# A change to a kernel

A Trainium2 kernel in Tile for eight cores. Each change is traced through the code before it is run; then its result is given, and at the end why.

## The reference

~~~python
import numpy as np
import jax
import jax.numpy as jnp
def _softmax(x, axis=-1):
    return jax.nn.softmax(x, axis=axis)
def _gelu(x):
    return jax.nn.gelu(x, approximate=True)
def _silu(x):
    return jax.nn.silu(x)
def _sigmoid(x):
    return jax.nn.sigmoid(x)
def _layernorm(x, axis=-1, eps=1e-05):
    m = jnp.mean(x, axis=axis, keepdims=True)
    v = jnp.var(x, axis=axis, keepdims=True)
    return (x - m) / jnp.sqrt(v + eps)
def _scatter_add(tgt, idx, src, axis=0):
    return tgt.at[idx].add(src)
def _segment_sum(src, seg, n):
    return jax.ops.segment_sum(src, seg, n)
kernel_name = 'mk_xattn_ffn_d1_seqx_r8_f5614c'
def setup_float32(seed: int=0):
    np.random.seed(seed)
    _w = jnp.asarray
    def _rec_inputs():
        import jax
        import jax.numpy as jnp
        _rk = jax.random.key(0)
        x = -0.0003929 + 0.9999 * jax.random.normal(jax.random.fold_in(_rk, 1), (4, 256, 256), jnp.float32)
        _lenS = 256 - jax.random.randint(jax.random.fold_in(_rk, 7), (4,), 0, max(1, 256 // 4) + 1, jnp.int32)
        _lenS2 = 256 - jax.random.randint(jax.random.fold_in(_rk, 8), (4,), 0, max(1, 256 // 4) + 1, jnp.int32)
        _ctx_2048P = jax.random.normal(jax.random.fold_in(_rk, 11), (4, 16, 256), jnp.float32)
        _ctx_2048c = jax.random.dirichlet(jax.random.fold_in(_rk, 511), 0.3 * jnp.ones((16,), jnp.float32), (4, 256))
        _ctx_2048t = jnp.einsum('bsk,bkd->bsd', _ctx_2048c, _ctx_2048P)
        _ctx_2048t = _ctx_2048t * jax.lax.rsqrt(jnp.mean(jnp.square(_ctx_2048t)) + 1e-12) * 0.953939
        ctx_2048 = -0.000514642 + 1.00011 * (_ctx_2048t + 0.3 * jax.random.normal(jax.random.fold_in(_rk, 611), (4, 256, 256), jnp.float32))
        return (x, ctx_2048)
    x, ctx_2048 = _rec_inputs()
    def _L0_xattn_setup():
        import jax, jax.numpy as jnp
        import numpy as np
        DIM = 256
        NHEADS = 32
        HEAD_DIM = DIM // NHEADS
        EPS = 1e-06
        def _rmsnorm(t):
            return t * jax.lax.rsqrt(jnp.mean(t * t, axis=-1, keepdims=True) + EPS)
        key = jax.random.key(0)
        kx, kc, kq, kk, kv = jax.random.split(key, 5)
        x = jax.random.normal(kx, (2, 512, DIM), dtype=jnp.float32)
        context = jax.random.normal(kc, (2, 64, DIM), dtype=jnp.float32)
        std = 0.02
        Wq = jax.random.normal(kq, (DIM, DIM), dtype=jnp.float32) * std
        Wk = jax.random.normal(kk, (DIM, DIM), dtype=jnp.float32) * std
        Wv = jax.random.normal(kv, (DIM, DIM), dtype=jnp.float32) * std
        return {'x': x, 'context': context, 'Wq': Wq, 'Wk': Wk, 'Wv': Wv}
    _L0_xattn_all = _L0_xattn_setup()
    _L0_xattn_in = {k: v for k, v in _L0_xattn_all.items() if k in ('Wq', 'Wk', 'Wv')}
    del _L0_xattn_all
    def _L0_ffn_setup():
        import jax, jax.numpy as jnp
        import numpy as np
        B, S, H = (2, 256, 256)
        I = 512
        E = 8
        TOP_K = 4
        key = jax.random.key(0)
        k0, k1, k2, k3, k4 = jax.random.split(key, 5)
        scale = 0.02
        return {'hidden_states': jax.random.normal(k0, (B, S, H), dtype=jnp.float32), 'router_w': jax.random.normal(k1, (H, E), dtype=jnp.float32) * scale, 'w1': jax.random.normal(k2, (E, H, I), dtype=jnp.float32) * scale, 'w2': jax.random.normal(k3, (E, I, I), dtype=jnp.float32) * scale, 'w3': jax.random.normal(k4, (E, I, H), dtype=jnp.float32) * scale}
    _L0_ffn_all = _L0_ffn_setup()
    _L0_ffn_in = {k: v for k, v in _L0_ffn_all.items() if k in ('router_w', 'w1', 'w2', 'w3')}
    del _L0_ffn_all
    return {'x': x, 'ctx_2048': ctx_2048, 'L0_xattn_Wq': _L0_xattn_in['Wq'], 'L0_xattn_Wk': _L0_xattn_in['Wk'], 'L0_xattn_Wv': _L0_xattn_in['Wv'], 'L0_ffn_router_w': _L0_ffn_in['router_w'], 'L0_ffn_w1': _L0_ffn_in['w1'], 'L0_ffn_w2': _L0_ffn_in['w2'], 'L0_ffn_w3': _L0_ffn_in['w3']}
def reference_float32(x, ctx_2048, L0_xattn_Wq, L0_xattn_Wk, L0_xattn_Wv, L0_ffn_router_w, L0_ffn_w1, L0_ffn_w2, L0_ffn_w3):
    import jax
    import jax.numpy as jnp
    def _L0_xattn_ref(x, context, Wq, Wk, Wv):
        import jax, jax.numpy as jnp
        import numpy as np
        DIM = 256
        NHEADS = 32
        HEAD_DIM = DIM // NHEADS
        EPS = 1e-06
        def _rmsnorm(t):
            return t * jax.lax.rsqrt(jnp.mean(t * t, axis=-1, keepdims=True) + EPS)
        b, n, _ = x.shape
        m = context.shape[1]
        q = x @ Wq.T
        k_raw = context @ Wk.T
        v_raw = context @ Wv.T
        q = q.reshape(b, n, NHEADS, HEAD_DIM).transpose(0, 2, 1, 3)
        kv = jnp.concatenate([k_raw, v_raw], axis=-1)
        kv = kv.reshape(b, m, NHEADS, HEAD_DIM, 2)
        k = kv[..., 0].transpose(0, 2, 1, 3)
        v = kv[..., 1].transpose(0, 2, 1, 3)
        q = _rmsnorm(q)
        k = _rmsnorm(k)
        scale = HEAD_DIM ** (-0.5)
        scores = jnp.einsum('bhnd,bhmd->bhnm', q, k) * scale
        attn = jax.nn.softmax(scores, axis=-1)
        out = jnp.einsum('bhnm,bhmd->bhnd', attn, v)
        return out.transpose(0, 2, 1, 3).reshape(b, n, NHEADS * HEAD_DIM)
    def _L0_ffn_ref(hidden_states, router_w, w1, w2, w3):
        import jax, jax.numpy as jnp
        import numpy as np
        B, S, H = (2, 256, 256)
        I = 512
        E = 8
        TOP_K = 4
        b, s, h = hidden_states.shape
        x = hidden_states.reshape(-1, h)
        T = x.shape[0]
        router_logits = x @ router_w
        router_probs = jax.nn.softmax(router_logits, axis=-1)
        top_k_probs, top_k_idx = jax.lax.top_k(router_probs, TOP_K)
        top_k_probs = top_k_probs / jnp.sum(top_k_probs, axis=-1, keepdims=True)
        gates = jnp.zeros((T, E), dtype=x.dtype)
        gates = gates.at[jnp.arange(T)[:, None], top_k_idx].add(top_k_probs)
        h1 = jax.nn.silu(jnp.einsum('th,ehi->eti', x, w1))
        h2 = jax.nn.silu(jnp.einsum('eti,eij->etj', h1, w2))
        out_e = jnp.einsum('etj,ejh->eth', h2, w3)
        out = jnp.einsum('eth,te->th', out_e, gates)
        return out.reshape(b, s, h)
    x = x + _L0_xattn_ref(_layernorm(x, axis=-1), ctx_2048, L0_xattn_Wq, L0_xattn_Wk, L0_xattn_Wv)
    x = x + _L0_ffn_ref(_layernorm(x, axis=-1), L0_ffn_router_w, L0_ffn_w1, L0_ffn_w2, L0_ffn_w3)
    return x
_drawn_inputs = setup_float32
def setup_float32(seed=0):
    import zlib
    import numpy as np
    out = dict(_drawn_inputs(seed))
    spreads = {}
    factors = {'L0_ffn_router_w': 8.0, 'L0_ffn_w1': 6.723, 'L0_ffn_w2': 6.649, 'L0_ffn_w3': 6.636}
    for name, (base, spread) in spreads.items():
        noise = np.random.default_rng([zlib.crc32(name.encode()), seed]).standard_normal(out[name].shape)
        drawn = base * np.exp(spread * noise) if base else spread * noise
        out[name] = jnp.asarray(drawn.astype(out[name].dtype))
    for name, factor in factors.items():
        out[name] = (out[name] * factor).astype(out[name].dtype)
    return out
def setup_inputs():
    return {k: jnp.asarray(v).astype(jnp.bfloat16) for k, v in setup_float32(0).items()}
def reference(**inputs):
    out = reference_float32(**{k: v.astype(jnp.float32) for k, v in inputs.items()})
    return jax.tree.map(lambda v: v.astype(jnp.bfloat16), out)
~~~

## The kernel

This version passes the check below.

~~~python
import concourse.bass as bass
import concourse.tile as tile
from concourse import libnrt, mybir
from contextlib import ExitStack
F32 = mybir.dt.float32
BF16 = mybir.dt.bfloat16
AF = mybir.ActivationFunctionType
ALU = mybir.AluOpType
AX = mybir.AxisListType
ET = mybir.EngineType
def input_shard_spec():
    return {
        "x": (("core_a", "core_b"), "hbm", None),
        "ctx_2048": (("core_a", "core_b"), None, None),
    }
def kernel(tc, ins, outs):
    nc = tc.nc
    out = outs[0]
    x_d, ctx_d = ins["x"], ins["ctx_2048"]
    wq_d, wk_d, wv_d = ins["L0_xattn_Wq"], ins["L0_xattn_Wk"], ins["L0_xattn_Wv"]
    rw_d = ins["L0_ffn_router_w"]
    w1_d, w2_d, w3_d = ins["L0_ffn_w1"], ins["L0_ffn_w2"], ins["L0_ffn_w3"]
    E = 8
    S = lambda i: slice(i * 128, (i + 1) * 128)
    with ExitStack() as st:
        cp = st.enter_context(tc.tile_pool(name="const", bufs=1))
        wp = st.enter_context(tc.tile_pool(name="work", bufs=2))
        psS = st.enter_context(tc.tile_pool(name="psS", bufs=2, space=bass.MemoryType.PSUM))
        psW = st.enter_context(tc.tile_pool(name="psW", bufs=3, space=bass.MemoryType.PSUM))
        psD = st.enter_context(tc.tile_pool(name="psD", bufs=1, space=bass.MemoryType.PSUM))
        st.enter_context(tc.manual_schedule(engines={ET.PE, ET.Activation, ET.DVE, ET.SP, ET.Pool}))
        x_s = cp.tile([128, 256], BF16, name="x_s")
        ctx_s = cp.tile([128, 2, 256], BF16, name="ctx_s")
        wk_s = cp.tile([128, 2, 256], BF16, name="wk_s")
        wq_s = cp.tile([128, 2, 256], BF16, name="wq_s")
        wvT = cp.tile([128, 2, 256], BF16, name="wvT")
        rw_s = cp.tile([128, 2, 8], BF16, name="rw_s")
        nc.sync.dma_start(out=x_s[:], in_=x_d[0, :, :])
        nc.sync.dma_start(out=ctx_s[:], in_=ctx_d[0, :, :].rearrange("(c p) d -> p c d", p=128))
        nc.sync.dma_start(out=wk_s[:], in_=wk_d[:, :].rearrange("(p s) d -> p s d", s=2))
        nc.sync.dma_start(out=wq_s[:], in_=wq_d[:, :].rearrange("(c p) d -> p c d", p=128))
        nc.sync.dma_start_transpose(out=wvT[:], in_=wv_d[:, :])
        nc.sync.dma_start(out=rw_s[:], in_=rw_d[:, :].rearrange("(c p) e -> p c e", p=128))
        w1_s = [cp.tile([128, 2, 512], BF16, name=f"w1_{e}") for e in range(E)]
        w2_s = [cp.tile([128, 4, 512], BF16, name=f"w2_{e}") for e in range(E)]
        w3_s = [cp.tile([128, 4, 256], BF16, name=f"w3_{e}") for e in range(E)]
        w_sb, w_dr = {1: w1_s, 2: w2_s, 3: w3_s}, {1: w1_d, 2: w2_d, 3: w3_d}
        for k, e in ([(1, e) for e in range(6)] + [(2, e) for e in range(4)] + [(2, 4), (1, 6), (1, 7), (2, 5), (3, 0), (2, 6), (3, 1), (2, 7)]
                     + [(3, e) for e in range(2, 8)]):
            nc.sync.dma_start(out=w_sb[k][e][:], in_=w_dr[k][e, :, :].rearrange("(c p) i -> p c i", p=128))
        nc.scalar.preload_act_table_set("natural_log_exp_and_others")
        warm = cp.tile([128, 512], BF16, name="warm")
        ones_b = cp.tile([128, 128], BF16, name="ones_b")
        eps6 = cp.tile([128, 1], F32, name="eps6")
        ident = cp.tile([128, 128], BF16, name="ident")
        b0 = cp.tile([128, 16, 8], BF16, name="b0")
        blk = cp.tile([128, 16, 8], BF16, name="blk")
        nc.vector.memset(ones_b[:], 1.0)
        nc.vector.memset(warm[:], 0.0)
        nc.vector.memset(eps6[:], 1e-6)
        eps_hi = 1.046875 * 2.0 ** -20
        epsr = cp.tile([64, 256], BF16, name="epsr")
        nc.gpsimd.memset(epsr[0:32, :], eps_hi / 32)
        nc.gpsimd.memset(epsr[32:64, :], (1e-6 - eps_hi) / 32)
        nc.gpsimd.memset(b0[:], 0.125)
        nc.gpsimd.affine_select(b0[:], b0[:], pattern=[[-8, 16], [0, 8]], compare_op=ALU.is_ge, fill=0.0, base=0, channel_multiplier=1)
        nc.gpsimd.affine_select(blk[:], b0[:], pattern=[[8, 16], [0, 8]], compare_op=ALU.is_ge, fill=0.0, base=7, channel_multiplier=-1)
        nc.gpsimd.affine_select(ident[:], ones_b[:], pattern=[[-1, 128]], compare_op=ALU.is_equal, fill=0.0, base=0, channel_multiplier=1)
        mask = cp.tile([128, 8, 64], BF16, name="mask")
        blk8 = cp.tile([128, 8, 1], BF16, name="blk8")
        nc.vector.tensor_tensor(blk8[:], blk[:, 0:8, 0:1], blk[:, 8:16, 0:1], op=ALU.add)
        nc.vector.tensor_scalar(mask[:], blk8[:].to_broadcast([128, 8, 64]), 8.0, None, op0=ALU.mult)
        ebase = cp.tile([128, 8], F32, name="ebase")
        every = cp.tile([128, 7, 256], BF16, name="every")
        mhalf = cp.tile([128, 1], F32, name="mhalf")
        vaug = cp.tile([128, 2, 34, 9], BF16, name="vaug")
        def keep_warm(n, cols=128, where=(psD, "d")):
            wps = where[0].tile([128, 512], F32, tag=where[1], name="wps")
            for _ in range(n):
                nc.tensor.matmul(wps[:, 0:cols], lhsT=warm[:, 0:128], rhs=warm[:, 0:cols], start=True, stop=True)
        def tposes(dst, blocks, eng, ps=None):
            n = len(blocks[0])
            if ps is None:
                ps = psW.tile([128, 2, n * 128], BF16, tag="w", name="ps_t")
            for ic in range(2):
                for oc in range(n):
                    nc.tensor.transpose(ps[:, ic, S(oc)], blocks[ic][oc], ident[:])
            if eng == "v":
                nc.vector.tensor_copy(dst, ps[:])
            else:
                nc.scalar.copy(dst, ps[:])
        wqT = cp.tile([128, 2, 256], BF16, name="wqT")
        xcT = cp.tile([128, 2, 128], BF16, name="xcT")
        stt = wp.tile([128, 6], F32, name="st_a")
        mv = wp.tile([128, 2], F32, name="mv_a")
        xc = wp.tile([128, 256], BF16, name="xc")
        ev = wp.tile([128, 1], F32, name="ev")
        evd = cp.tile([128, 128], BF16, name="evd")
        ctxT = cp.tile([128, 2, 256], BF16, name="ctxT")
        wkTe = cp.tile([128, 2, 128], BF16, name="wkTe")
        wkTo = cp.tile([128, 2, 128], BF16, name="wkTo")
        nc.gpsimd.memset(vaug[:, :, 0:32, 8:9], 1.0)
        nc.gpsimd.memset(vaug[:, :, 32:34, :], 0.0)
        nc.gpsimd.memset(ebase[:], 2.718281828459045)
        nc.gpsimd.memset(mhalf[:], -0.5)
        p_s = [cp.tile([128, 17, 64], BF16, name=f"p_s{k}") for k in range(3)]
        for k in range(3):
            nc.gpsimd.memset(p_s[k][:, 16, :], 0.0)
        both = cp.tile([128, 128], BF16, name="both")
        attb = [cp.tile([128, 8, 2, 8], BF16, name=f"attb{k}") for k in range(2)]
        for k in range(2):
            nc.gpsimd.memset(attb[k][:], 0.0)
        nc.gpsimd.memset(every[:], 0.0)
        keep_warm(19)
        nc.vector.bn_stats(stt[:], x_s[:])
        nc.vector.bn_aggr(mv[:], stt[:])
        nc.vector.tensor_scalar(xc[:], x_s[:], mv[:, 0:1], None, op0=ALU.subtract)
        tposes(ctxT[:], [[ctx_s[:, oc, S(ic)] for oc in range(2)] for ic in range(2)], "v")
        tposes(wkTe[:], [[wk_s[:, 0, S(ic)]] for ic in range(2)], "a")
        tposes(xcT[:], [[xc[:, S(ic)]] for ic in range(2)], "v")
        tposes(wqT[:, :, S(0)], [[wq_s[:, 0, S(ic)]] for ic in range(2)], "a", psD.tile([128, 2, 128], BF16, tag="d", name="wq_ps"))
        nc.vector.tensor_scalar(ev[:], mv[:, 1:2], 1e-5, 1e-6, op0=ALU.add, op1=ALU.mult)
        nc.vector.tensor_scalar(evd[:], ident[:], ev[:, 0:1], None, op0=ALU.mult)
        kT_ps = [psS.tile([128, 256], F32, tag="s", name="kT_ps")[:], None]
        tposes(wqT[:, :, S(1)], [[wq_s[:, 1, S(ic)]] for ic in range(2)], "v", psS.tile([128, 2, 128], BF16, tag="s", name="wq_ps"))
        blk2 = blk[:].rearrange("p a b -> p (a b)")
        qT_ps = [None, None]
        kT = cp.tile([128, 2, 256], BF16, name="kT")
        qn = [None, None]
        qT_ps[0] = psS.tile([128, 128], F32, tag="s", name="qT_ps")[:]
        def rows(t, ic, s):
            return t[:, ic, :].rearrange("p (o s) -> p s o", s=2)[:, s, :]
        def qproj(oc):
            if oc == 1:
                qT_ps[1] = psW.tile([128, 128], F32, tag="w", name="qT_ps")[:]
            for ic in range(2):
                nc.tensor.matmul(qT_ps[oc], lhsT=wqT[:, ic, S(oc)], rhs=xcT[:, ic, :], start=ic == 0, stop=ic == 1)
        def kproj(oc):
            if oc == 1:
                kT_ps[1] = psD.tile([128, 256], F32, tag="d", name="kT_ps")[:]
            for ic in range(2):
                nc.tensor.matmul(kT_ps[oc], lhsT=(wkTe[:, ic, :], rows(wvT, ic, 0))[oc], rhs=ctxT[:, ic, :], start=ic == 0, stop=ic == 1)
        def square(ps, n):
            sq = wp.tile([128, n], BF16, name="sq", bufs=4)
            nc.scalar.activation(sq[:], ps, AF.Square)
            return sq
        def meansq(sq, n, q, ps=None):
            ms = psW.tile([128, n], F32, tag="w", name="ms") if ps is None else ps
            nc.tensor.matmul(ms[:], lhsT=blk2, rhs=sq[:], start=True, stop=not q)
            if q:
                nc.tensor.matmul(ms[:], lhsT=ones_b[:], rhs=evd[:], start=False, stop=True)
            return ms
        def lnx(ms, n, q):
            ln = wp.tile([128, n], F32, name="ln", bufs=4)
            if q:
                nc.scalar.activation(ln[:], ms[:], AF.Ln)
            else:
                nc.scalar.activation(ln[:], ms[:], AF.Ln, bias=eps6[:, 0:1])
            return ln
        def expx(ln, n):
            rs = wp.tile([128, n], F32, name="rr", bufs=4)
            nc.scalar.activation(rs[:], ln[:], AF.Exp, scale=-0.5)
            return rs
        def qnorm(oc, rq):
            qn[oc] = cp.tile([128, 1, 128], BF16, name=f"qn{oc}")
            nc.vector.scalar_tensor_tensor(qn[oc][:, 0, :], qT_ps[oc], 8.0 ** -0.5, rq, op0=ALU.mult, op1=ALU.mult)
        qbd = [None] * 8
        def blockdiag(i, eng=nc.vector):
            half, u = divmod(i, 4)
            oc, g = divmod(u, 2)
            qbd[i] = wp.tile([128, 4, 64], BF16, name="qbd", bufs=8)
            eng.tensor_tensor(qbd[i][:], qn[oc][:, :, 64 * half:64 * half + 64].to_broadcast([128, 4, 64]), mask[:, 4 * g:4 * g + 4, :], op=ALU.mult)
        kproj(0)
        sq_k0 = square(kT_ps[0], 256)
        qproj(0)
        sq_q0 = square(qT_ps[0], 128)
        qm = cp.tile([128, 4, 64], F32, name="qm")
        nc.vector.tensor_tensor(qm[:], qT_ps[0][:, 0:64].unsqueeze(1).to_broadcast([128, 4, 64]), mask[:, 0:4, :], op=ALU.mult)
        qproj(1)
        sq_q1 = square(qT_ps[1], 128)
        ms_k0 = meansq(sq_k0, 256, False)
        ln_k0 = lnx(ms_k0, 256, False)
        ms_q0 = meansq(sq_q0, 128, True)
        ln_q0 = lnx(ms_q0, 128, True)
        kproj(1)
        ms_1 = psW.tile([128, 384], F32, tag="w", name="ms")
        nc.tensor.matmul(ms_1[:, 0:128], lhsT=blk2, rhs=sq_q1[:], start=True, stop=False)
        nc.tensor.matmul(ms_1[:, 0:128], lhsT=ones_b[:], rhs=evd[:], start=False, stop=True)
        nc.tensor.matmul(ms_1[:, 128:384], lhsT=ones_b[0:64, :], rhs=epsr[:], start=True, stop=False)
        keep_warm(5, 128, (psW, "w"))
        sq_k1 = square(kT_ps[1], 256)
        rq0 = expx(ln_q0, 128)
        rk0 = expx(ln_k0, 256)
        qbd[0] = wp.tile([128, 4, 64], BF16, name="qbd", bufs=8)
        nc.vector.scalar_tensor_tensor(qbd[0][:], qm[:], 8.0 ** -0.5, rq0[:, 0:64].unsqueeze(1).to_broadcast([128, 4, 64]), op0=ALU.mult, op1=ALU.mult)
        nc.vector.tensor_tensor(kT[:, 0, :], kT_ps[0], rk0[:], op=ALU.mult)
        qnorm(0, rq0[:])
        nc.gpsimd.tensor_tensor(both[:, 0:64], ident[:, 0:64], ident[:, 64:128], op=ALU.add)
        nc.gpsimd.tensor_copy(both[:, 64:128], both[:, 0:64])
        nc.tensor.matmul(ms_1[:, 128:384], lhsT=blk2, rhs=sq_k1[:], start=False, stop=True)
        tposes(wkTo[:], [[wk_s[:, 1, S(ic)]] for ic in range(2)], "v")
        r_1 = expx(lnx(ms_1, 384, True), 384)
        blockdiag(1)
        qnorm(1, r_1[:, 0:128])
        for i in range(4, 8):
            blockdiag(i, nc.gpsimd)
        s_ps = [None] * 8
        o_ps = {}
        P = (slice(0, 64), slice(64, 128))
        def score(i):
            oc = i % 4 // 2
            s_ps[i] = psS.tile([128, 2, 2, 4, 64], F32, tag="s", name="s_ps")
            for kc in range(2):
                for ab in range(2):
                    nc.tensor.matmul(s_ps[i][:, ab, kc, :, :], lhsT=kT[P[ab], oc, S(kc)], rhs=qbd[i][P[ab], :, :], start=True, stop=True)
        def probs(i):
            nc.scalar.activation(p_s[i % 3][:, 0:16, :].rearrange("p a t -> p (a t)"), s_ps[i][:].rearrange("p a k j t -> p (a k j t)"), AF.Exp)
        def pv(i, n=3):
            half, u = divmod(i, 4)
            oc, g = divmod(u, 2)
            if half == 1:
                if g == 0:
                    o_ps[half, oc] = psW.tile([128, 8, 2, 9], F32, tag="w", name="o_ps")
                for ab in range(2):
                    for j in range(0, 4, 2):
                        h = 8 * ab + 4 * g + j
                        for kc in range(2):
                            b = 8 * ab + 4 * kc + j
                            w = p_s[i % 3][:, b:b + 2, :]
                            nc.tensor.matmul(o_ps[half, oc][:, h // 2, :, :], lhsT=w.rearrange("p a t -> p (a t)"), rhs=vaug[:, kc, 16 * oc + h:16 * oc + h + 2, :], start=kc == 0, stop=kc == 1)
                return
            o_ps[i] = psW.tile([128, 2, 4, 27], F32, tag="w", name="o_ps")
            for ab in range(2):
                for j in range(4):
                    h = 8 * ab + 4 * g + j
                    for kc in range(2):
                        b = 8 * ab + 4 * kc + j
                        w = p_s[i % 3][:, b:b + 2, :]
                        nc.tensor.matmul(o_ps[i][:, ab, j, 0:9 * n], lhsT=w.rearrange("p a t -> p (a t)"), rhs=vaug[:, kc, 16 * oc + h:16 * oc + h + n, :], start=kc == 0, stop=kc == 1)
        acc = cp.tile([128, 256], F32, name="acc")
        st_b = cp.tile([128, 4, 6], F32, name="st_b")
        mv_b = cp.tile([128, 2], F32, name="mv_b")
        rs_b = cp.tile([128, 1], F32, name="rs_b")
        ve_b = cp.tile([128, 1], F32, name="ve_b")
        yn = cp.tile([128, 256], BF16, name="yn")
        ynf = cp.tile([128, 256], F32, name="ynf")
        yc = cp.tile([128, 256], BF16, name="yc")
        ylo = cp.tile([128, 256], BF16, name="ylo")
        ynT = cp.tile([128, 2, 128], BF16, name="ynT")
        yloT = cp.tile([128, 2, 128], BF16, name="yloT")
        def heads_b(pt):
            o = o_ps[1, pt]
            rden = [wp.tile([128, 8], F32, name="rden_b", bufs=4) for _ in P]
            for s, p in enumerate(P):
                nc.vector.reciprocal(rden[s][p, :], o[p, :, s, 8])
            for s, p in enumerate(P):
                nc.vector.tensor_tensor(attb[pt][p, :, s, :], o[p, :, s, 0:8], rden[s][p, :].unsqueeze(2).to_broadcast([64, 8, 8]), op=ALU.mult)
        def join_b(pt, pool):
            ps = pool[0].tile([128, 128], F32, tag=pool[1], name="ps_b")
            nc.tensor.matmul(ps[:], lhsT=both[:], rhs=attb[pt][:].rearrange("p h s d -> p (h s d)"), start=True, stop=True)
            return ps
        def finish_b(ps):
            p = P[1]
            for pt in range(2):
                nc.vector.tensor_tensor(acc[p, S(pt)], ps[pt][p, :], x_s[p, S(pt)], op=ALU.add)
            for pt in range(2):
                nc.vector.bn_stats(st_b[p, pt, :], acc[p, S(pt)])
                if pt == 0:
                    nc.vector.tensor_scalar(st_b[p, 0, 2:3], st_b[p, 0, 2:3], 256 * 1e-5, None, op0=ALU.add)
        def finish_unit(i):
            p = P[0]
            o = o_ps[i]
            rden = wp.tile([128, 2, 4], F32, name="rden_u")
            att = wp.tile([128, 2, 4, 8], F32, name="att_u")
            nc.vector.reciprocal(rden[p], o[p, :, :, 8])
            yield
            nc.vector.tensor_tensor(att[p], o[p, :, :, 0:8], rden[p].unsqueeze(3).to_broadcast([64, 2, 4, 8]), op=ALU.mult)
            yield
            ac, xs = (t[p, S(i // 2)].rearrange("p (a g f) -> p a g f", a=2, g=2)[:, :, i % 2, :] for t in (acc, x_s))
            nc.vector.tensor_tensor(ac, att[p].rearrange("p a j d -> p a (j d)"), xs, op=ALU.add)
            yield
            nc.vector.bn_stats(st_b[p, i, :], ac)
            if i == 0:
                nc.vector.tensor_scalar(st_b[p, 0, 2:3], st_b[p, 0, 2:3], 256 * 1e-5, None, op0=ALU.add)
            yield
        def stats(half):
            p = P[half]
            nc.vector.bn_aggr(mv_b[p, :], st_b[p, 0:4 - 2 * half, :].rearrange("p a b -> p (a b)"))
            nc.gpsimd.tensor_tensor(rs_b[p, :], mv_b[p, 1:2], mhalf[p, :], op=ALU.pow)
            nc.vector.tensor_scalar(yc[p, :], acc[p, :], mv_b[p, 0:1], None, op0=ALU.subtract)
        def normalize(half):
            p = P[half]
            nc.vector.tensor_scalar(yn[p, :], yc[p, :], rs_b[p, 0:1], None, op0=ALU.mult)
        def transpose_half(half):
            p = P[half]
            ps = psD.tile([128, 2, 64], BF16, tag="d", name="ps_y")
            for ic in range(2):
                nc.tensor.transpose(ps[:, ic, :], yn[p, S(ic)], ident[p, p])
            nc.vector.tensor_copy(ynT[:, :, p], ps[:])
        mine = cp.tile([128, 256], BF16, name="mine")
        gate = cp.tile([128, 8], F32, name="gate")
        h1 = [None] * E
        h2 = [None] * E
        for e in range(E):
            h1[e] = wp.tile([128, 4, 128], BF16, name="h1", bufs=E)
            h2[e] = wp.tile([128, 4, 128], BF16, name="h2", bufs=E)
        def h1_mm(e, ps, p):
            for c in range(4):
                for ic in range(2):
                    nc.tensor.matmul(ps[:, c, :], lhsT=w1_s[e][:, ic, S(c)], rhs=ynT[:, ic, p], start=ic == 0, stop=ic == 1)
        def H1set(e, n, half, where=(psS, "s"), mid=None):
            ps = where[0].tile([128, n, 4, 64], F32, tag=where[1], name="h1_ps")
            pv_ = [ps[:, k, :, :] for k in range(n)]
            for k in range(n):
                h1_mm(e + k, pv_[k], P[half])
                if mid and k == 0:
                    mid()
            for k in range(n):
                nc.scalar.activation(h1[e + k][:, :, P[half]], pv_[k], AF.Silu)
        def H1(e):
            ps = psS.tile([128, 4, 128], F32, tag="s", name="h1_ps")
            h1_mm(e, ps, slice(0, 128))
            nc.scalar.activation(h1[e][:], ps[:], AF.Silu)
        def H2(e, half=None):
            p = slice(0, 128) if half is None else P[half]
            n = 128 if half is None else 64
            ps = psW.tile([128, 4, n], F32, tag="w", name="h2_ps")
            for c in range(4):
                for ic in range(4):
                    nc.tensor.matmul(ps[:, c, :], lhsT=w2_s[e][:, ic, S(c)], rhs=h1[e][:, ic, p], start=ic == 0, stop=ic == 3)
            nc.scalar.activation(h2[e][:, :, p], ps[:], AF.Silu)
        def Y(e, halves=False):
            dst = mine if e == E - 1 else acc
            if not halves:
                ps = psW.tile([128, 256], F32, tag="w", name="y_ps")
                for ic in range(4):
                    nc.tensor.matmul(ps[:], lhsT=h2[e][:, ic, :], rhs=w3_s[e][:, ic, :], start=ic == 0, stop=ic == 3)
            for c in range(2):
                if halves:
                    pool, tag = ((psW, "w"), (psS, "s"))[c]
                    half = pool.tile([128, 128], F32, tag=tag, name="y_ps")
                    for ic in range(4):
                        nc.tensor.matmul(half[:], lhsT=h2[e][:, ic, :], rhs=w3_s[e][:, ic, S(c)], start=ic == 0, stop=ic == 3)
                src = half[:] if halves else ps[:, S(c)]
                nc.vector.scalar_tensor_tensor(dst[:, S(c)], src, gate[:, e:e + 1], acc[:, S(c)], op0=ALU.mult, op1=ALU.add)
        lg = cp.tile([128, 8], F32, name="lg")
        def router_lo():
            nc.gpsimd.tensor_scalar(ynf[:], acc[:], mv_b[:, 0:1], rs_b[:, 0:1], op0=ALU.subtract, op1=ALU.mult)
            nc.gpsimd.tensor_tensor(ylo[:], ynf[:], yn[:], op=ALU.subtract)
        def router_tposes():
            tposes(yloT[:], [[ylo[:, S(ic)]] for ic in range(2)], "v", psD.tile([128, 2, 128], BF16, tag="d", name="ps_l"))
        def router(pool=True):
            lg_ps = psD.tile([128, 8], F32, tag="d", name="lg_ps")
            n = 0
            for t in (ynT, yloT):
                for ic in range(2):
                    nc.tensor.matmul(lg_ps[:], lhsT=t[:, ic, :], rhs=rw_s[:, ic, :], start=n == 0, stop=n == 3)
                    n += 1
            top = wp.tile([128, 8], F32, name="top")
            sel = wp.tile([128, 8], F32, name="sel")
            ex = wp.tile([128, 8], F32, name="ex")
            dsum = wp.tile([128, 1], F32, name="dsum")
            nc.vector.tensor_copy(lg[:], lg_ps[:])
            nc.vector.max(top[:], lg[:])
            nc.vector.tensor_scalar(sel[:], lg[:], top[:, 3:4], None, op0=ALU.is_ge)
            nc.vector.tensor_scalar(lg[:], lg[:], top[:, 0:1], None, op0=ALU.subtract)
            if pool:
                nc.gpsimd.tensor_tensor(ex[:], ebase[:], lg[:], op=ALU.pow)
            else:
                nc.scalar.activation(ex[:], lg[:], AF.Exp)
            nc.vector.tensor_tensor(ex[:], ex[:], sel[:], op=ALU.mult)
            nc.vector.reduce_sum(dsum[:], ex[:], axis=AX.X)
            nc.vector.reciprocal(dsum[:], dsum[:])
            nc.vector.tensor_scalar(gate[:], ex[:], dsum[:, 0:1], None, op0=ALU.mult)
        bound = cp.tile([128, 4], F32, name="bound")
        safe = cp.tile([128, 1], BF16, name="safe")
        flag = cp.tile([1, 1], mybir.dt.int32, name="flag")
        guarded = (ET.PE, ET.Activation, ET.DVE)
        regs = nc.alloc_registers("unsafe", engines=guarded)
        SAFE = 7.5
        def guard_bounds():
            for oc in range(2):
                nc.vector.tensor_reduce(bound[:, oc:oc + 1], qn[oc][:, 0, :], axis=AX.X, op=ALU.max, apply_absolute_value=True)
            nc.vector.tensor_reduce(bound[:, 2:4], kT[:], axis=AX.X, op=ALU.max, apply_absolute_value=True)
            nc.vector.tensor_tensor(bound[:, 0:2], bound[:, 0:2], bound[:, 2:4], op=ALU.mult)
            nc.vector.tensor_scalar(safe[:], bound[:, 0:1], bound[:, 1:2], SAFE, op0=ALU.add, op1=ALU.is_le)
        def guard_flag():
            n_ps = psD.tile([128, 1], F32, tag="d", name="n_ps")
            nc.tensor.matmul(n_ps[:], lhsT=ones_b[:], rhs=safe[:], start=True, stop=True)
            nc.vector.tensor_scalar(flag[:], n_ps[0:1, :], 127.5, None, op0=ALU.is_lt)
        def true_max_path():
            keep_warm(20)
            attf = cp.tile([128, 32, 8], F32, name="attf")
            for g in range(8):
                oc, j = divmod(4 * g, 16)
                fq = wp.tile([128, 4, 128], BF16, name="fq")
                nc.vector.scalar_tensor_tensor(fq[:], qn[oc][:].to_broadcast([128, 4, 128]), 8.0, blk[:, j:j + 4, 0:1].to_broadcast([128, 4, 128]), op0=ALU.mult, op1=ALU.mult)
                f_ps = psS.tile([128, 4, 256], F32, tag="s", name="f_ps")
                for h in range(4):
                    nc.tensor.matmul(f_ps[:, h, :], lhsT=fq[:, h, :], rhs=kT[:, oc, :], start=True, stop=True)
                nmax = wp.tile([128, 4], F32, name="nmax")
                nc.vector.tensor_reduce(nmax[:], f_ps[:], axis=AX.X, op=ALU.max, negate=True)
                pf = wp.tile([128, 4, 256], BF16, name="pf")
                for h in range(4):
                    nc.scalar.activation(pf[:, h, :], f_ps[:, h, :], AF.Exp, bias=nmax[:, h:h + 1])
                t_ps = psW.tile([128, 4, 2, 128], BF16, tag="w", name="t_ps")
                for h in range(4):
                    for kc in range(2):
                        nc.tensor.transpose(t_ps[:, h, kc, :], pf[:, h, S(kc)], ident[:])
                pfT = wp.tile([128, 4, 2, 128], BF16, name="pfT")
                nc.vector.tensor_copy(pfT[:], t_ps[:])
                of = psW.tile([128, 4, 9], F32, tag="w", name="of")
                for h in range(4):
                    for kc in range(2):
                        nc.tensor.matmul(of[:, h, :], lhsT=pfT[:, h, kc, :], rhs=vaug[:, kc, 4 * g + h, :], start=kc == 0, stop=kc == 1)
                fden = wp.tile([128, 4], F32, name="fden")
                nc.vector.reciprocal(fden[:], of[:, :, 8])
                nc.vector.tensor_tensor(attf[:, 4 * g:4 * g + 4, :], of[:, :, 0:8], fden[:].unsqueeze(2).to_broadcast([128, 4, 8]), op=ALU.mult)
            nc.vector.tensor_tensor(acc[:], attf[:].rearrange("p h d -> p (h d)"), x_s[:], op=ALU.add)
            nc.vector.bn_stats(st_b[:, 0, :], acc[:])
            nc.vector.bn_aggr(mv_b[:], st_b[:, 0, :])
            nc.vector.tensor_scalar(ve_b[:], mv_b[:, 1:2], 1e-5, None, op0=ALU.add)
            nc.scalar.activation(ve_b[:], ve_b[:], AF.Ln)
            nc.scalar.activation(rs_b[:], ve_b[:], AF.Exp, scale=-0.5)
            nc.vector.tensor_scalar(ynf[:], acc[:], mv_b[:, 0:1], rs_b[:, 0:1], op0=ALU.subtract, op1=ALU.mult)
            nc.vector.tensor_copy(yn[:], ynf[:])
            nc.vector.tensor_tensor(ylo[:], ynf[:], yn[:], op=ALU.subtract)
            for half in range(2):
                transpose_half(half)
            router_tposes()
            router(False)
            for e in range(E):
                H1(e)
            for e in range(E):
                H2(e)
            for e in range(E):
                Y(e)
        score(0)
        probs(0)
        score(1)
        probs(1)
        nc.vector.tensor_tensor(kT[:, 1, :], kT_ps[1], r_1[:, 128:384], op=ALU.mult)
        blockdiag(2)
        v_ps = psW.tile([128, 2, 256], F32, tag="w", name="v_ps")
        for kc in range(2):
            for s in range(2):
                vo = v_ps[:, kc, :].rearrange("p (s o) -> p s o", s=2)[:, s, :]
                for ic in range(2):
                    nc.tensor.matmul(vo, lhsT=ctxT[:, ic, S(kc)], rhs=(wkTo[:, ic, :], rows(wvT, ic, 1))[s], start=ic == 0, stop=ic == 1)
        keep_warm(5, 128)
        nc.vector.tensor_copy(vaug[:, :, 0:32, 0:8], v_ps[:].rearrange("p k (h d) -> p k h d", d=8))
        blockdiag(3)
        for i in range(6):
            if i == 3:
                pv(i, n=1)
            if i + 2 < 8:
                score(i + 2)
                probs(i + 2)
            if i != 3:
                pv(i)
            if i == 0 or i == 1:
                for _ in finish_unit(i):
                    pass
            if i == 4:
                keep_warm(8)
            if i == 3:
                for _ in zip(finish_unit(2), finish_unit(3)):
                    pass
                stats(0)
        normalize(0)
        transpose_half(0)
        heads_b(0)
        pv(6)
        H1set(0, 2, 0, (psW, "w"), mid=lambda: pv(7))
        heads_b(1)
        ps_b = [join_b(0, (psD, "d"))]
        H1set(2, 2, 0)
        ps_b.append(join_b(1, (psW, "w")))
        finish_b(ps_b)
        H1set(4, 2, 0)
        stats(1)
        normalize(1)
        router_lo()
        H2(0, 0)
        H2(1, 0)
        H2(2, 0)
        H2(3, 0)
        transpose_half(1)
        H2(4, 0)
        guard_bounds()
        H1set(0, 4, 1)
        H1set(4, 2, 1)
        H2(0, 1)
        H2(1, 1)
        router_tposes()
        H2(2, 1)
        router()
        H2(3, 1)
        H1(6)
        guard_flag()
        nc.reg_load(regs[ET.DVE], flag[:])
        H2(4, 1)
        H1(7)
        H2(5)
        Y(0)
        H2(6)
        Y(1)
        Y(2)
        Y(3)
        Y(4)
        H2(7)
        for e in range(5, E):
            Y(e, True)
        nc.reg_load(regs[ET.PE], flag[:])
        nc.reg_load(regs[ET.Activation], flag[:])
        unsafe = nc.snap(regs, engines=guarded, donate=True)
        with tc.If(unsafe > 0):
            true_max_path()
        rows_out = out[:, :, :].rearrange("b s d -> (b s) d").rearrange("(r p) f -> p r f", p=128)
        nc.sync.dma_start(out=rows_out[:, 0, :], in_=mine[:])
        with tc.collective(replica_groups=[list(range(8))], shared_outs=[every[:]], sems=1) as cc:
            (recv,) = cc.sems
            for arm in tc.SwitchCoreId([ET.Pool]):
                rank, node = arm.logical % 8, arm.node_id_4
                phys = [libnrt.logical_to_physical_core_id(arm.logical - rank + r, node) % 128 for r in range(8)]
                masks = [libnrt.get_dma_mask_from_physical(phys[r], phys[0]) for r in range(8)]
                if rank:
                    to = libnrt.PhysicalAddress.from_phys(phys[0], node_id=node)
                    cc.remote_dma(every[:, rank - 1, :], mine[:], remote_sem=recv, pid=to.pnc, routing_id=to.rid, dma_engine_mask=masks[rank])
                else:
                    cc.wait_entry_barrier(synchronizes=[])
                    cc.wait_inc(recv, sum(m.bit_count() for m in masks[1:]), acquire=[every[:]])
        nc.sync.dma_start(out=rows_out[:, 1:8, :], in_=every[:])
~~~

## The check

Each version is built for the chip and then run in the instruction-level simulator with its race detector on. The run must end, and the outputs must be finite and agree with the reference within bounds. A version can fail by a data race, a semaphore race, a deadlock, NaN or inf, wrong values, a read of memory that it has not written, or a refusal by the build. The simulator fills memory that was never written with NaN and refuses most reads of bytes that still belong to an earlier tile. Tile gives a tile its slot at its first write; tiles of one tag take their slots in the order in which the code first writes them, while other ready work may be reordered; a deadlock over slots is found when the kernel is built. The race detector takes semaphore waits and drains, with what follows from them, as order. Queue order serves between TensorE's matmuls and transposes, except in the row-tile case below; on another engine it does not order a compute instruction's write after an earlier compute instruction's read, whatever the distance. It also counts as data races, when nothing orders them, two engines on one PSUM bank and 32-partition quadrant, reads included; two matmuls from different row tiles of one tiling mode into one bank and quadrant; and two Pool instructions in which different Q7 cores both read or both write the same 16 partitions, the cores being counted from each operand's start partition. A wait on an engine's compute instruction covers its earlier compute instructions. Most reads of SBUF or PSUM bytes last written under another tensor's name are refused, padding included.

## Change 1, to the kernel above

~~~diff
--- before.py
+++ after.py
@@ -103,8 +103,8 @@
         nc.gpsimd.memset(vaug[:, :, 32:34, :], 0.0)
         nc.gpsimd.memset(ebase[:], 2.718281828459045)
         nc.gpsimd.memset(mhalf[:], -0.5)
-        p_s = [cp.tile([128, 17, 64], BF16, name=f"p_s{k}") for k in range(3)]
-        for k in range(3):
+        p_s = [cp.tile([128, 17, 64], BF16, name=f"p_s{k}") for k in range(4)]
+        for k in range(4):
             nc.gpsimd.memset(p_s[k][:, 16, :], 0.0)
         both = cp.tile([128, 128], BF16, name="both")
         attb = [cp.tile([128, 8, 2, 8], BF16, name=f"attb{k}") for k in range(2)]
@@ -214,7 +214,7 @@
                 for ab in range(2):
                     nc.tensor.matmul(s_ps[i][:, ab, kc, :, :], lhsT=kT[P[ab], oc, S(kc)], rhs=qbd[i][P[ab], :, :], start=True, stop=True)
         def probs(i):
-            nc.scalar.activation(p_s[i % 3][:, 0:16, :].rearrange("p a t -> p (a t)"), s_ps[i][:].rearrange("p a k j t -> p (a k j t)"), AF.Exp)
+            nc.scalar.activation(p_s[i % 4][:, 0:16, :].rearrange("p a t -> p (a t)"), s_ps[i][:].rearrange("p a k j t -> p (a k j t)"), AF.Exp)
         def pv(i, n=3):
             half, u = divmod(i, 4)
             oc, g = divmod(u, 2)
@@ -226,7 +226,7 @@
                         h = 8 * ab + 4 * g + j
                         for kc in range(2):
                             b = 8 * ab + 4 * kc + j
-                            w = p_s[i % 3][:, b:b + 2, :]
+                            w = p_s[i % 4][:, b:b + 2, :]
                             nc.tensor.matmul(o_ps[half, oc][:, h // 2, :, :], lhsT=w.rearrange("p a t -> p (a t)"), rhs=vaug[:, kc, 16 * oc + h:16 * oc + h + 2, :], start=kc == 0, stop=kc == 1)
                 return
             o_ps[i] = psW.tile([128, 2, 4, 27], F32, tag="w", name="o_ps")
@@ -235,7 +235,7 @@
                     h = 8 * ab + 4 * g + j
                     for kc in range(2):
                         b = 8 * ab + 4 * kc + j
-                        w = p_s[i % 3][:, b:b + 2, :]
+                        w = p_s[i % 4][:, b:b + 2, :]
                         nc.tensor.matmul(o_ps[i][:, ab, j, 0:9 * n], lhsT=w.rearrange("p a t -> p (a t)"), rhs=vaug[:, kc, 16 * oc + h:16 * oc + h + n, :], start=kc == 0, stop=kc == 1)
         acc = cp.tile([128, 256], F32, name="acc")
         st_b = cp.tile([128, 4, 6], F32, name="st_b")
@@ -447,26 +447,34 @@
                 vo = v_ps[:, kc, :].rearrange("p (s o) -> p s o", s=2)[:, s, :]
                 for ic in range(2):
                     nc.tensor.matmul(vo, lhsT=ctxT[:, ic, S(kc)], rhs=(wkTo[:, ic, :], rows(wvT, ic, 1))[s], start=ic == 0, stop=ic == 1)
-        keep_warm(5, 128)
+        keep_warm(1, 128)
         nc.vector.tensor_copy(vaug[:, :, 0:32, 0:8], v_ps[:].rearrange("p k (h d) -> p k h d", d=8))
         blockdiag(3)
-        for i in range(6):
-            if i == 3:
-                pv(i, n=1)
-            if i + 2 < 8:
-                score(i + 2)
-                probs(i + 2)
-            if i != 3:
-                pv(i)
-            if i == 0 or i == 1:
-                for _ in finish_unit(i):
-                    pass
-            if i == 4:
-                keep_warm(8)
-            if i == 3:
-                for _ in zip(finish_unit(2), finish_unit(3)):
-                    pass
-                stats(0)
+        def finish_units(*units):
+            for _ in zip(*(finish_unit(i) for i in units)):
+                pass
+        def next_unit(i):
+            score(i)
+            probs(i)
+        next_unit(2)
+        keep_warm(4, 128)
+        next_unit(3)
+        pv(0)
+        finish_units(0)
+        pv(1)
+        finish_units(1)
+        next_unit(4)
+        pv(2)
+        pv(3, n=1)
+        next_unit(5)
+        finish_units(2)
+        finish_units(3)
+        stats(0)
+        next_unit(6)
+        pv(4)
+        keep_warm(8)
+        next_unit(7)
+        pv(5)
         normalize(0)
         transpose_half(0)
         heads_b(0)
~~~

### Trace

1. The diff, hunk by hunk.
 - Hunk 1: `p_s` goes from 3 to 4 tiles of `[128, 17, 64]` BF16, and the Pool memset of block 16 runs for k = 0..3.
 - Hunks 2 to 4: `p_s[i % 3]` becomes `p_s[i % 4]` in `probs` and in both arms of `pv`.
 - Hunk 5: `keep_warm(5, 128)` becomes 1 before the `vaug` copy plus 4 after unit 2's score (tag "d"). The `range(6)` loop is written out through `finish_units` and `next_unit`. This touches tags "s", "w", "d", `rden_u` and `att_u`.

2. Space. One more `p_s` costs 17·64·2 = 2176 bytes per partition. The large holders are w1 at 8·2048 = 16384, w2 at 8·4096 = 32768, w3 at 8·2048 = 16384, and h1 with h2 at 16·1024 = 16384. That is 81920 bytes against about 208 KiB usable, and the remaining tiles are of a few KiB or less each. PSUM is unaltered: psS 2 slots of 4 KiB (4 banks), psW 3, psD 1, making 8.

3. Unrolled order. Old: n2, pv0, fu0, n3, pv1, fu1, n4, pv2, pv3(n=1), n5, fu2/fu3 interleaved, stats, n6, pv4, warm 8, n7, pv5. New: n2, warm 4, n3, pv0, fu0, pv1, fu1, n4, pv2, pv3(n=1), n5, fu2, fu3, stats, n6, pv4, warm 8, n7, pv5. So n3 moves ahead of pv0 and fu0, and fu2/fu3 become sequential. Every unit 0..7 still gets one score and one probs, and pv6 and pv7 still follow below.

4. Does any `probs` overwrite a `p_s` still needed? Slots are 0,1,2,3,0,1,2,3. probs(3) takes `p_s[3]`, with no earlier content in blocks 0..15. probs(4) takes `p_s[0]` after pv(0) in the text; probs(5) takes `p_s[1]` after pv(1); probs(6) takes `p_s[2]` after pv(2); probs(7) takes `p_s[3]` after pv(3). Each pv(i) then finds unit i's data: pv(4) slot 0, pv(5) slot 1, pv(6) slot 2, pv(7) slot 3. The ACT write after the PE read is a cross-engine hazard on a tracked tile, so Tile emits the wait. With three slots, n3 before pv0 would have overwritten unit 0; the modulus is changed at all three places, which settles it.

5. Is block 16 of `p_s[3]` written before it is read? In pv(3), ab=1, kc=1, j=3 gives b = 8+4+3 = 15, and `w = p_s[i % 4][:, b:b + 2, :]` reads blocks 15 and 16. Block 15 comes from probs(3), and block 16 from `nc.gpsimd.memset(p_s[k][:, 16, :], 0.0)` with k = 3. Units 4..7 use j = 0 and 2, so their top block is 15. The bytes are initialized, under the right name. The extra memset sits among Pool memsets of other tiles and starts at partition 0, so each Q7 core keeps its own 16 partitions; it shares no bytes with its neighbours.

6. Does tag "s" stall? Score tiles need 2·2·4·64·4 = 4096 bytes, two banks. score(2) waits for probs(0) to release, score(3) for probs(1), score(4) for probs(2). ACT runs probs 0,1,2,3,4 in that order, none of which needs a pv before the fourth slot is reused. score(3) also needs `qbd[3]` from `blockdiag(3)`, issued on DVE before fu0. DVE reaches it after the `kT` product, `blockdiag(2)` and the `vaug` copy; that copy needs only the `v_ps` matmuls, which PE issued before score(2). No cycle arises here.

7. Tag "w", three slots: v_ps, o0, o1, o2, o3, o(1,0). v_ps is read by the `vaug` copy, ahead of `blockdiag(3)` on DVE. o3 needs the slot of o0 back, released by fu0, which is ahead on DVE and waits only on pv(0). o(1,0), in pv(4), needs fu1, which waits only on pv(1). Would fu2 before fu3 block anything? fu2 waits on pv(2) and fu3 on pv(3), both issued on PE before fu2 is written and depending only on fu0/fu1 for slots. The wait graph stays acyclic.

8. Tag "d": kT_ps[1], then wps (1 matmul), wps (4), wps (8), ps_y. The first wps waits for the DVE `kT[:, 1, :]` product, written before it. The second and third follow only PE writes. `warm` is fully set by `nc.vector.memset(warm[:], 0.0)`. No reader exists for these tiles, and moving four warm matmuls changes no value.

9. PSUM banks. In score, ab=0 fills 512 fp32 in one bank and ab=1 the next, so the two 64-row tiles write separate banks; score(3) now follows four full-height warm matmuls in a psD bank of its own. The Trainium skill's PSUM page says any two engines on one bank and quadrant collide, ACT against DVE included. Here ACT reads psS tiles while DVE reads psW `o_ps`, and live tiles have separate banks; DVE on o2 and PE on o3 are separate tiles too. Each slot reuse waits for the previous tile's readers.

10. `finish_units(0)` builds a one-generator zip, which runs the generator to its end. `finish_units(2)` then (3) performs the same four stages each, including `bn_stats(st_b[p, i, :], ac)`; the 256·1e-5 addition for i == 0 remains in unit 0. `rden_u` and `att_u` have two buffers, and units 2 and 3 take those of 0 and 1 after their final reads, with DVE order and Tile's waits behind them. `stats(0)` reads `st_b[p, 0:4, :]` after all four are written. The DVE page warns that consecutive DVE instructions do not make a read after a write safe by order alone; sequential units put dependent operations side by side, such as reciprocal then multiply. These are plain tile accesses, so Tile's RAW tracking supplies the semaphore, as it must for fu0 run alone.

11. pv(3, n=1) writes columns 0:9 of each 27-column group, and unit 3 reads only `[:, :, :, 8]` and `0:8`. Nothing unwritten is read. `vaug` heads reach 16+15+3 = 34 at most in unit 2 or 3's range, inside the 34 allocated, and the DVE copy precedes pv(0) in the text.

12. Weighing: no certain or possible fault was found. The riskiest new access is the early probs(3) ahead of pv(0); it is closed by `p_s[i % 4]` together with the `range(4)` memset. The forecast is that the build accepts the kernel, the run ends, and the same values come out as before.

Verdict before the run: it passes the check (chance of passing: 94 in 100).

### Result

The version passed the check.

## Why change 1 passed

A near version gave wrong values:

~~~text
AssertionError: relative error 4.669892e-02 > 2e-2
assert 0.04669891813935397 < 0.02
~~~

From that version to this one:

~~~diff
--- before.py
+++ after.py
@@ -104,6 +104,6 @@
         nc.gpsimd.memset(ebase[:], 2.718281828459045)
         nc.gpsimd.memset(mhalf[:], -0.5)
-        p_s = [cp.tile([128, 17, 64], BF16, name=f"p_s{k}") for k in range(3)]
-        for k in range(3):
+        p_s = [cp.tile([128, 17, 64], BF16, name=f"p_s{k}") for k in range(4)]
+        for k in range(4):
             nc.gpsimd.memset(p_s[k][:, 16, :], 0.0)
         both = cp.tile([128, 128], BF16, name="both")
@@ -215,5 +215,5 @@
                     nc.tensor.matmul(s_ps[i][:, ab, kc, :, :], lhsT=kT[P[ab], oc, S(kc)], rhs=qbd[i][P[ab], :, :], start=True, stop=True)
         def probs(i):
-            nc.scalar.activation(p_s[i % 3][:, 0:16, :].rearrange("p a t -> p (a t)"), s_ps[i][:].rearrange("p a k j t -> p (a k j t)"), AF.Exp)
+            nc.scalar.activation(p_s[i % 4][:, 0:16, :].rearrange("p a t -> p (a t)"), s_ps[i][:].rearrange("p a k j t -> p (a k j t)"), AF.Exp)
         def pv(i, n=3):
             half, u = divmod(i, 4)
@@ -227,5 +227,5 @@
                         for kc in range(2):
                             b = 8 * ab + 4 * kc + j
-                            w = p_s[i % 3][:, b:b + 2, :]
+                            w = p_s[i % 4][:, b:b + 2, :]
                             nc.tensor.matmul(o_ps[half, oc][:, h // 2, :, :], lhsT=w.rearrange("p a t -> p (a t)"), rhs=vaug[:, kc, 16 * oc + h:16 * oc + h + 2, :], start=kc == 0, stop=kc == 1)
                 return
@@ -236,5 +236,5 @@
                     for kc in range(2):
                         b = 8 * ab + 4 * kc + j
-                        w = p_s[i % 3][:, b:b + 2, :]
+                        w = p_s[i % 4][:, b:b + 2, :]
                         nc.tensor.matmul(o_ps[i][:, ab, j, 0:9 * n], lhsT=w.rearrange("p a t -> p (a t)"), rhs=vaug[:, kc, 16 * oc + h:16 * oc + h + n, :], start=kc == 0, stop=kc == 1)
         acc = cp.tile([128, 256], F32, name="acc")
~~~

The place most likely to break is the move of unit 3's exponentials ahead of unit 0's product. The new order issues `next_unit(2)`, `next_unit(3)` and only then `pv(0)`, so units 0 to 3 hold probabilities at once.

With `p_s[i % 4]` in `probs` and both arms of `pv`, unit 3 writes `p_s[3]`. Slots 0, 1, 2 and 3 are rewritten by units 4 to 7 only after `pv(0)`, `pv(1)`, `pv(2)` and `pv(3)`. `range(4)` also gives `p_s[3]` its zero block 16, which `pv(3)` reads at b = 15.

The near version has three tiles and `i % 3`. There `probs(3)` writes `p_s[0]` before `pv(0)` is traced. Tracked dependencies then faithfully keep that order, so `pv(0)` takes unit 3's probabilities for unit 0: heads 0 to 3 and 8 to 11, on the first 64 rows. All other units still find their own data. The message gives finite values with relative error 4.67e-2 against 2e-2, and the slot lines are the only difference; it names no tile.

Before the change the loop ran `pv(0)` in trip 0 and `probs(3)` in trip 1, so three tiles were enough. The deciding rule, one live tile per unit between write and last read in code order, comes from the code.

The trace in hindsight. Step 4 decided it: it ran the slots and stated that with three slots "n3 before pv0 would have overwritten unit 0", which the near version's run bears out.

Step 6 is false in "none of which needs a pv before the fourth slot is reused": `probs(4)` rewrites `p_s[0]` and waits for `pv(0)`, as step 4 says. PE issues `pv(0)` before `score(4)`, so no cycle follows.

Step 7 is false in "depending only on fu0/fu1 for slots": o2 takes the slot of `v_ps`, freed by the `vaug` copy, and o3 takes o0's, freed by fu0; fu1 frees o1 for the first half-1 tile. The graph stays acyclic.

Step 11 is false in "reach 16+15+3 = 34 at most": unit 3 has n = 1, giving 16+15+1 = 32, and unit 2 ends at 16+11+3 = 30.

The pass settles the slot and ordering doubts of steps 6 to 10 for the simulator; the chip is not run.

To carry over. When a change issues a producer earlier than an older unit's consumer, count the units alive at once in the new code order and compare that with the modulus of the hand-rotated buffers; tracked dependencies preserve a wrong overwrite order as faithfully as a right one.
